# A change to a kernel

A Trainium2 kernel in raw Bass. Each change is traced through the code before it is run; then its result is given, and at the end why.

## The inputs

From the reference program:

~~~python
kernel_name = 'mk_decoder_preln_d1_seqx_r4_2e1123'
~~~

The reference program's inputs, by name, type and shape:

~~~text
x: float32 [32, 112, 256]
ctx_1024: float32 [32, 375, 256]
mask_BxSxS2_ik1: int32 [32, 112, 375]
L0_attn_norm1_w: float32 [256]
L0_attn_Wq: float32 [256, 256]
L0_attn_Wk: float32 [256, 256]
L0_attn_Wv: float32 [256, 256]
L0_attn_beta_w: float32 [256, 1]
L0_attn_beta_b: float32 [1]
L0_attn_Wo: float32 [256, 256]
L0_attn_alpha_logit: float32 [256]
L0_attn_norm2_w: float32 [256]
L0_attn_w_gate: float32 [256, 512]
L0_attn_w_up: float32 [256, 512]
L0_attn_w_down: float32 [512, 256]
L0_xattn_wq: float32 [256, 256]
L0_xattn_wk: float32 [256, 256]
L0_xattn_wv: float32 [256, 256]
L0_xattn_w_out: float32 [256, 256]
L0_ffn_gate_w: float32 [6, 256]
L0_ffn_gate_b: float32 [6]
L0_ffn_ew1: float32 [6, 256, 256]
L0_ffn_ew2: float32 [6, 256, 256]
L0_ffn_ew3: float32 [6, 256, 256]
L0_ffn_fc1: float32 [256, 256]
L0_ffn_fc2: float32 [256, 256]
L0_ffn_fc3: float32 [256, 256]
~~~

## The kernel

This version passes the check below. Parts that the changes do not touch are left out, as marked.

~~~python
from contextlib import ExitStack
import numpy as np
import concourse.bass as bass
from concourse import mybir
ALU = mybir.AluOpType
ACT = mybir.ActivationFunctionType
F32 = mybir.dt.float32
F32R = mybir.dt.float32r
BF16 = mybir.dt.bfloat16
I32 = mybir.dt.int32
AX = mybir.AxisListType.X
P = 128
B, T, D = 32, 112, 256
S2 = 375
HEADS, HD = 16, 16
FF = 512
NE, EW = 6, 256
GB = 4
G = B // GB
GT = GB * T
DC = D // P
FC = FF // P
KC = 3
KP = S2 // KC
S2E = S2 + 1
# ... lines 26 to 30 left out
BIG = float(2 ** 40)
ROWS = 3 * HD
STAGES = 4
RB = 3
ROUNDS = (B - 3) // RB
DENSE = (3, 7)
HPB = 4
# ... lines 38 to 55 left out
def decoder_layer(nc, io, out):
    with ExitStack() as ctx:
        def sb_in(scope):
            return lambda name, shape, dt=F32: scope.enter_context(nc.sbuf_tensor(name, shape, dt))
        def sem(name):
            return ctx.enter_context(nc.semaphore(name))
        sb = sb_in(ctx)
        psum = ctx.enter_context(nc.psum_tensor("psum", [P, 8, 512], F32))
        bank = [psum[:, i, :] for i in range(8)]
        x = sb("x_res", [T, B, D])
        ident = sb("ident_sb", [P, P])
        pcol = sb("pcol", [P, 4, DC])
        alpha = sb("alpha", [P, 2, DC])
        betab = sb("betab", [T, 2])
# ... lines 70 to 77 stand in the diff
        stats = sb("stats", [T, GB, 6])
        mv = sb("mv", [T, GB, 2])
        rs = sb("rs", [T, 2, GB])
        small = sb("small", [T, 6, GB])
        with ExitStack() as scope:
# ... lines 83 to 86 left out
            wparts = {}
# ... lines 88 to 113 left out
            for name, chunks, width in (("gate", DC, FF), ("up", DC, FF), ("down", FC, D)):
                wparts[name] = tuple(w1(f"w{name}_{part}", [P, chunks, width], F32R) for part in ("hi", "lo"))
            h2Thi = w1("h2Thi", [P, DC, GT], F32R)
            h2Tlo = w1("h2Tlo", [P, DC, GT], F32R)
            x1 = w1("x1", [T, GB, D])
            sg = w1("sg", [P, 2, GT])
            hid = w1("hid", [P, 2, GT])
            hidhi = w1("hidhi", [P, FC, GT], F32R)
# ... lines 122 to 130 stand in the diff
            h2 = w2("h2", [T, D])
            h2T = w2("h2T", [P, DC, T])
            qhi = w2("qhi", [P, DC, T], F32R)
            qlo = w2("qlo", [P, DC, T], F32R)
            khi = w2("khi", [P, DC, S2E], F32R)
            klo = w2("klo", [P, DC, S2E], F32R)
# ... lines 137 to 169 left out
        apart = {nc.gpsimd.engine: sem("pool_waited"), nc.vector.engine: sem("dve_waited")}
        names = """x_in0 x_in w_in2 router_in c_in c_in2 setup_pool setup_act setup_dve alpha_t alpha_d w_hi w_lo
            bn1 var1 rs1 xn1 h1 blog ht_ps ht_hi ht_lo q_ps k_ps v_ps q_sb va_sb v_scan tanh_b ksq kscale_a root_b kscale_b kscale_c kscale
            kt_sb kT_ps vt_ps kT_sb vt_sb gram_ps aq_ps negs cmask tri0a tri0 aT_sb
# ... lines 174 to 180 stand in the diff
        def cols(j, width=T):
            return slice(j * width, (j + 1) * width)
        def head(stack, hd):
            return stack[:, hd % (HEADS // DC), hd // (HEADS // DC)]
        def down_bank(e):
            return 0 if e < NE else 6
        def over_rows(mask):
            return masks[:, mask, :].unsqueeze(1).broadcast_to([T, GB, T])
        def wait_apart(eng, semaphore, value):
            eng.wait_ge(semaphore, value)
            eng.sem_inc(apart[eng.engine], 1)
        def ahead(t, par, rows):
            return t + (par + rows) // RB, (par + rows) % RB
        def filled(t):
            return t * 48 + 48
        def split_weights():
            pieces = []
            for name, arg, norm in (("q", "L0_attn_Wq", 0), ("k", "L0_attn_Wk", 0), ("v", "L0_attn_Wv", 0), ("o", "L0_attn_Wo", None),
                                    ("gate", "L0_attn_w_gate", 1), ("up", "L0_attn_w_up", 1)):
                src = io[arg].rearrange("(c p) n -> p c n", p=P)
                for n in range(src.shape[2] // D):
                    pieces.append((src[:, :, cols(n, D)], [w[:, :, cols(n, D)] for w in wparts[name]], norm))
# ... lines 203 to 212 stand in the diff
            return isinstance(b, int) and b == row
        @block.sync
        def _(sp):
            def load_x(g, done):
                sp.dma_start(x[:, g * GB:(g + 1) * GB, :], io["x"][g * GB:(g + 1) * GB].rearrange("b t d -> t b d")).then_inc(s[done], 16)
            def load_piece(k):
                if k >= STAGES:
                    sp.wait_ge(s["w_lo"], k - STAGES + 1)
                sp.dma_start(stage[:, k % STAGES], pieces[k][0]).then_inc(s[f"stage{k % STAGES}"], 16)
            load_x(0, "x_in0")
            for k in range(STAGES):
                load_piece(k)
            for g in range(1, G):
# ... lines 226 to 250 stand in the diff
                                                         (qst, qhi, 0, "q_hi", 1, "qst"), (qst, qhi, 1, "q_hi", 1, "qst"), (qst, qlo, 2, "q_lo", 1, "qst")):
                    sp.wait_ge(s2[ready], count * (b + 1))
                    dst = tile[par][r * HD:(r + 1) * HD]
                    sp.dma_start(dst.bitcast(F32), src[:].bitcast(F32)).then_inc(s2[f"{done}{par}"], 16)
            def spread_max(t, par):
                b = t * RB + par
                sp.wait_ge(s2["negm"], b + 1)
# ... lines 258 to 279 stand in the diff
            step(ROUNDS, 0, load=ROUNDS * RB + 3 < B)
            step(ROUNDS, 1, load=ROUNDS * RB + 4 < B)
# ... lines 282 to 288 stand in the diff
                sp.dma_start(out[bass.ds(g * GB, GB)].rearrange("b t d -> t b d"), x[:, bass.ds(g * GB, GB), :]).then_inc(s3["x_out"], 16)
            sp.wait_ge(s3["x_out"], 16 * G)
        @block.gpsimd
        def _(pool):
            pool.dma_start(betab[:, 0:1], io["L0_attn_beta_b"].partition_broadcast(T)).then_inc(s["c_in2"], 16)
            pool.dma_start(wbeta[:], io["beta_row"].partition_broadcast(T)).then_inc(s["c_in2"], 16)
            pool.dma_start(bjunk[:, 0], io["norm1_row"].partition_broadcast(T)).then_inc(s["c_in2"], 16)
            pool.dma_start(keep[:], io["keep"]).then_inc(s["c_in2"], 16)
            pool.dma_start(masks[:], io["masks"]).then_inc(s["c_in2"], 16)
            pool.dma_start(gateb[:], io["L0_ffn_gate_b"].partition_broadcast(T)).then_inc(s["c_in2"], 16)
# ... lines 299 to 301 left out
            def powers(g):
                pool.wait_ge(s["var1"], g + 1)
                nc.gpsimd.tensor_tensor(rs[:], rs[:], half[:, 0:1, :].broadcast_to([T, 2, GB]), op=ALU.pow).then_inc(s["rs1"], 1)
            def root_beta(g):
                wait_apart(pool, s["tanh_b"], g + 1)
                nc.gpsimd.tensor_scalar(small[:, 0], small[:, 0], 0.5, 0.5, ALU.mult, ALU.add).then_inc(s["kscale_a"], 1)
                pool.wait_ge(s["kscale_a"], g + 1)
                nc.gpsimd.tensor_tensor(small[:, 1], small[:, 0], half[:, 1, :], op=ALU.pow).then_inc(s["root_b"], 1)
            def add_attention(p):
                pool.wait_ge(s["x1_sb"], p + 1)
                nc.gpsimd.tensor_tensor(x[:, bass.ds(p * GB, GB), :], x[:, bass.ds(p * GB, GB), :], x1[:], op=ALU.add).then_inc(s["x_plus"], 1)
            def step(g, mlp=True, ahead=True):
                wait_apart(pool, s["ksq"], g + 1)
                nc.gpsimd.tensor_scalar(small[:, 2], small[:, 2], 1e-24, None, ALU.max).then_inc(s["kscale_b"], 1)
                pool.wait_ge(s["kscale_b"], g + 1)
                nc.gpsimd.tensor_tensor(small[:, 3], small[:, 2], half[:, 0, :], op=ALU.pow).then_inc(s["kscale_c"], 1)
                pool.wait_ge(s["kscale_c"], g + 1)
                pool.wait_ge(s["root_b"], g + 1)
                nc.gpsimd.tensor_tensor(small[:, 4], small[:, 3], small[:, 1], op=ALU.mult).then_inc(s["kscale"], 1)
                if mlp:
                    add_attention(g - 1)
                pool.wait_ge(s["negs"], g + 1)
                for n in range(len(LEVELS)):
                    nc.gpsimd.tensor_tensor(cT[:, n], negT[:], over_rows(M_BT + 1 + n), op=ALU.mult).then_inc(s["cmask"], 1)
                    if n == 1 and ahead:
                        powers(g + 1)
                if ahead:
                    root_beta(g + 1)
                wait_apart(pool, s["x1_sq"], g + 1)
                nc.gpsimd.tensor_scalar(small[:, 5], small[:, 5], 1.0 / D, RMS_EPS, ALU.mult, ALU.add).then_inc(s["rms_a"], 1)
                pool.wait_ge(s["rms_a"], g + 1)
                nc.gpsimd.tensor_tensor(small[:, 5], small[:, 5], half[:, 0, :], op=ALU.pow).then_inc(s["rms"], 1)
# ... lines 334 to 336 left out
            with pool.Fori(1, G - 1) as g:
                step(g)
            step(G - 1, ahead=False)
            add_attention(G - 1)
# ... lines 341 to 356 stand in the diff
            def step(t, par, power=True):
                mask_bias(*ahead(t, par, 2))
                if power:
                    rsqrt(*ahead(t, par, 3))
# ... lines 361 to 364 left out
            pool.wait_ge(s["x_mlp"], G)
            nc.gpsimd.memset(vaug[1][:], 1.0)
            nc.gpsimd.memset(vaug[2][:], 1.0).then_inc(s2["ready"], 1)
# ... lines 368 to 376 left out
            def rsqrt_group(g):
                pool.wait_ge(s3["stat"], g + 1)
                nc.gpsimd.tensor_tensor(rs[:, 0, :], rs[:, 0, :], half[:, 0, :], op=ALU.pow).then_inc(s3["rs"], 1)
            pool.wait_ge(s2["x_new"], B)
# ... lines 381 to 384 left out
            nc.gpsimd.tensor_tensor(rlo[:], router[:], rhi[:].bitcast(F32), op=ALU.subtract).then_inc(s3["r_lo"], 1)
            for k in range(3 * (NE + 1)):
                n = PIECES + k
                pool.wait_ge(s[f"stage{n % STAGES}"], 16 * (n // STAGES + 1))
                nc.gpsimd.tensor_copy(ehi[k % 3][:, k // 3], stage[:, n % STAGES]).then_inc(s3["w_hi"], 1)
                pool.wait_ge(s3["w_hi"], k + 1)
                nc.gpsimd.tensor_tensor(elo[k % 3][:, k // 3], stage[:, n % STAGES], ehi[k % 3][:, k // 3].bitcast(F32), op=ALU.subtract).then_inc(s3["w_lo"], 1)
# ... lines 392 to 396 left out
        def _(pe):
# ... lines 398 to 403 left out
            def split_products(to, pairs):
                pairs = list(pairs)
                products = [(st[a], mv[b]) for a, b in ((0, 0), (0, 1), (1, 0)) for st, mv in pairs]
                for n, (st, mv) in enumerate(products):
                    mm = pe.matmul(to, st, mv, start=n == 0, stop=n == len(products) - 1)
                return mm
            def weight_cols(name, m):
                return [tuple(w[:, c, cols(m, P)] for w in wparts[name]) for c in range(DC)]
            def token_cols(parts, j, chunks=DC):
                return [tuple(part[:, c, cols(j)] for part in parts) for c in range(chunks)]
            def chunks_of(parts, chunks=DC):
                return [tuple(part[:, c] for part in parts) for c in range(chunks)]
# ... lines 416 to 440 left out
            def gate_up(p, m, alone=False):
                if alone and m == 1:
                    pe.wait_ge(s["x_mlp"], p)
                elif alone and m >= 2:
                    pe.wait_ge(s["hid"], FC * p + m - 1)
                elif m == 0:
                    pe.wait_ge(s["h2t_lo"], p + 1)
                elif m == 1:
                    pe.wait_ge(s["negs"], p + 2)
                    pe.wait_ge(s["aT_sb"], p + 2)
                else:
                    pe.wait_ge(s["hid"], FC * p + m)
                for name, b0, done in (("gate", 0, "g_ps"), ("up", 1, "u_ps")):
                    split_products(bank[mlp_bank(m, alone) + b0][:, 0:GT], zip(weight_cols(name, m), chunks_of((h2Thi, h2Tlo)))).then_inc(s[done], 1)
# ... lines 455 to 477 left out
            def double(g, n, mlp):
                for u in range(2):
                    it = 2 * n + u
                    pe.wait_ge(s["cmask"], len(LEVELS) * g + n + 1)
                    if n == 0:
                        pe.wait_ge(s["tri0"], g + 1)
                        pe.wait_ge(s["vt_sb"], g + 1)
                        if mlp:
                            pe.wait_ge(s["hid"], FC * (g - 1) + 1)
# ... lines 487 to 520 left out
            def step(g, mlp=True, ahead=True):
                p = g - 1
                project_k1(g)
                project_v1(g)
                if mlp:
                    transpose_h2(p)
                keys_values(g)
                if mlp:
                    gate_up(p, 0)
                for n in range(len(LEVELS)):
                    double(g, n, mlp)
                    if mlp and n < FC - 1:
                        gate_up(p, n + 1)
                    if mlp and n == FC:
                        mlp_down(p)
                solve_values(g)
                if ahead:
                    transpose_h1(g + 1)
                attend(g)
                if ahead:
                    project_q1(g + 1)
                project_o(g)
            pe.wait_ge(s["w_lo"], READY["v"])
            transpose_h1(0)
            project_q1(0)
            pe.wait_ge(s["w_lo"], READY["down"])
            step(0, mlp=False)
# ... lines 548 to 564 stand in the diff
                pe.wait_ge(s2["k_lo"], DC * (f + 1))
                for c in range(DC):
                    mm = pe.transpose(bank[DENSE[1]][:, cols(c)], h2[:, cols(c, P)], ident[0:T, 0:T])
                mm.then_inc(s2["hT_ps"], 1)
            def project_q(t, par):
                f = t * RB + par
                pe.wait_ge(s2["hT_sb"], f + 1)
# ... lines 572 to 574 left out
                mm.then_inc(s2["q_ps"], 1)
            def project_v(t, par, part):
                f = t * RB + par
                if part == 0:
                    pe.wait_ge(s2["q_lo"], f + 1)
                elif isinstance(f, int) and f < 2:
                    pe.wait_ge(s2["k_lo"], DC * f + 1)
# ... lines 582 to 589 stand in the diff
                for hd in heads:
                    if hd == 0:
                        pe.wait_ge(s2[f"qst{par}"], filled(t))
                        pe.wait_ge(s2[f"kst{par}"], filled(t))
                        if not is_row(n, 0):
# ... lines 595 to 597 left out
                    pe.matmul(bank[4 + hd % 2][0:T, 0:S2E], head(qst[par][0:ROWS], hd), head(kst[par][0:ROWS], hd), start=True, stop=True).then_inc(s2["max_ps"], 1)
# ... lines 599 to 602 left out
            def mask_scores(t, par, q):
                b = t * RB + par
                if q == 0:
                    pe.wait_ge(s2["negm_in"], 16 * (b + 1))
                    pe.wait_ge(s2["flags"], b + 1)
                pe.wait_ge(s2["exp"], SLOTS * b + q + 1)
                flags = flagk[:, par, q // HPB, :].unsqueeze(1).broadcast_to([KP, HPB, T])
# ... lines 610 to 615 left out
            def weighted_values(t, par, q):
                b = t * RB + par
                c3 = q // HPB
# ... lines 619 to 627 left out
            def transpose_o(t, par):
                p = t * RB + par
                pe.wait_ge(s2["pv_sb"], p + 1)
                if isinstance(p, int) and p >= B - 3:
                    pe.wait_ge(s2["v_sb"], 2 * B)
                    pe.wait_ge(s2["x_new"], p)
                else:
                    pe.wait_ge(s2["k_lo"], DC * (p + 3) + 1)
# ... lines 636 to 650 left out
            def step(t, par, first=False, following=2):
                prev, nxt, far = ahead(t, par, -1), ahead(t, par, 1), ahead(t, par, 2)
                for q in range(SLOTS):
                    mask_scores(t, par, q)
                    score(t, par, q, 0)
                    if following >= 1 and q < HEADS // 2:
                        row_max(*nxt, (2 * q,))
                    score(t, par, q, 1)
                    if following >= 1 and q < HEADS // 2:
                        row_max(*nxt, (2 * q + 1,))
                    if q == 9 and following >= 2:
                        project_v(*far, 1)
                    score(t, par, q, 2)
                    if q >= 2:
                        weighted_values(t, par, q - 2)
                    elif not first:
                        weighted_values(*prev, SLOTS - 2 + q)
                    score(t, par, q, 3)
                    if q == 0 and following >= 2:
                        project_k(*far, 0)
                    if q == 1 and following >= 2:
                        project_k(*far, 1)
                    if q == 3 and not first:
                        transpose_o(*prev)
                    if q == 4 and following >= 2:
                        transpose_h(*far)
                    if q == 5 and not first:
                        transpose_on(*prev)
                    if q == 6 and following >= 2:
                        project_q(*far)
                    if q == 7 and not first:
                        project_out(*prev)
                    if q == 8 and following >= 1:
                        transpose_max(*nxt)
# ... lines 685 to 699 stand in the diff
            project_k(0, 1, 1)
            transpose_h(0, 1)
            project_q(0, 1)
            project_v(0, 1, 0)
            project_v(0, 1, 1)
            pe.wait_ge(s["x_mlp"], G)
            row_max(0, 0, range(HEADS))
            transpose_max(0, 0)
            pe.wait_ge(s2["ones_in"], 16 * RB)
# ... lines 709 to 722 left out
            def expand(g, e):
                for m in range(DC):
                    it = DC * e + m
                    for w, b0, done, left in ((0, 4, "g_ps", "silu"), (1, 6, "u_ps", "hid")):
                        if m == 0:
                            pe.wait_ge(s3["w_lo"], 3 * e + w + 1)
# ... lines 729 to 736 left out
            def contract(g, e):
                pe.wait_ge(s3["w_lo"], 3 * e + 3)
# ... lines 739 to 775 left out
        def _(act):
# ... lines 777 to 781 left out
            def high_weights(k):
                act.wait_ge(s[f"stage{k % STAGES}"], 16 * (k // STAGES + 1))
                (hi, _), norm = pieces[k][1:]
                if norm is None:
                    last = nc.scalar.copy(hi, stage[:, k % STAGES])
                else:
                    for c in range(DC):
                        last = nc.scalar.activation(hi[:, c], stage[:, k % STAGES, c], ACT.Copy, scale=pcol[:, norm, c:c + 1])
                last.then_inc(s["w_hi"], 1)
# ... lines 791 to 793 left out
            def copy_q1(g):
                act.wait_ge(s["q_ps"], g + 1)
                nc.scalar.copy(qT[:], psum[:, 2:4, 0:GT]).then_inc(s["q_sb"], 1)
            def high_h2(p):
                act.wait_ge(s["h2t_ps"], p + 1)
                nc.scalar.copy(h2Thi[:], psum[:, 6:8, 0:GT]).then_inc(s["h2t_hi"], 1)
            def silu1(p, m, alone=False):
                act.wait_ge(s["g_ps"], FC * p + m + 1)
                if m >= 2:
                    act.wait_ge(s["hid"], FC * p + m - 1)
                nc.scalar.activation(sg[:, m % 2], bank[mlp_bank(m, alone)][:, 0:GT], ACT.Silu).then_inc(s["silu"], 1)
            def high_hidden1(p, m):
                act.wait_ge(s["hid"], FC * p + m + 1)
                nc.scalar.copy(hidhi[:, m], hid[:, m % 2]).then_inc(s["hid_hi"], 1)
# ... lines 808 to 810 left out
            def step(g, mlp=True, ahead=True):
                p = g - 1
                act.wait_ge(s["k_ps"], g + 1)
# ... lines 814 to 823 left out
                act.wait_ge(s["v_ps"], g + 1)
# ... lines 825 to 830 left out
                nc.scalar.copy(kT[:], psum[:, 2:4, 0:GT]).then_inc(s["kT_sb"], 1)
# ... lines 832 to 835 left out
                for n in range(len(LEVELS)):
                    if mlp and n < FC:
                        silu1(p, n)
                    for u in range(2):
                        act.wait_ge(s["xps"], 2 * len(LEVELS) * g + 2 * n + u + 1)
                        nc.scalar.copy(xq[:, 2 * u:2 * u + 2], bank[6 + u][0:T, 0:2 * T]).then_inc(s["xsb"], 1)
# ... lines 842 to 846 left out
                nc.scalar.copy(y[:].rearrange("t (u j) d -> t u (j d)", u=2), psum[0:T, 0:2, :]).then_inc(s["y_sb"], 1)
# ... lines 848 to 850 left out
                nc.scalar.copy(oThi[:], psum[:, 6:8, 0:GT]).then_inc(s["oT_hi"], 1)
                if ahead:
                    copy_q1(g + 1)
                act.wait_ge(s["x1_sb"], g + 1)
                for j in range(GB):
                    last = nc.scalar.activation(kt[:, j], x1[:, j], ACT.Square, accum_out=small[:, 5, j:j + 1])
                last.then_inc(s["x1_sq"], 1)
# ... lines 858 to 864 stand in the diff
            act.wait_ge(s["setup_act"], 1)
            act.wait_ge(s["alpha_d"], 2)
            beta_tanh(0)
            copy_q1(0)
            step(0, mlp=False)
            step(1)
# ... lines 871 to 876 stand in the diff
                if m == 0 and not is_row(f, 0):
# ... lines 878 to 884 stand in the diff
            def high_q(t, par):
                act.wait_ge(s2["q_ps"], t * RB + par + 1)
                nc.scalar.copy(qhi[:], bank[DENSE[1]][:, 2 * T:4 * T]).then_inc(s2["q_hi"], 1)
            def copy_v(t, par, part):
                act.wait_ge(s2[("v01_ps", "v_ps")[part]], t * RB + par + 1)
                if part == 0:
                    nc.scalar.copy(vaug[par][:, 0:2, :, 0:HD], bank[DENSE[1]][0:KP, :].rearrange("k (c h d) -> k c h d", c=2, d=HD)).then_inc(s2["v_sb"], 1)
                else:
                    nc.scalar.copy(vaug[par][:, 2, :, 0:HD], bank[DENSE[0]][0:KP, 0:D].rearrange("k (h d) -> k h d", d=HD)).then_inc(s2["v_sb"], 1)
# ... lines 894 to 896 left out
            def exponentials(t, par, q):
# ... lines 898 to 900 left out
                nc.scalar.activation(pr[q % PROBS][:].rearrange("k i q -> k (i q)"), bank[q % 3][0:KP, 0:GT], ACT.Exp, scale=1.0 / HD ** 0.5).then_inc(s2["exp"], 1)
            def copy_pv(t, par):
                p = t * RB + par
                act.wait_ge(s2["pv_done"], SLOTS * (p + 1) + PROBS)
                nc.scalar.copy(pv[:], bank[6][:, 0:GT]).then_inc(s2["pv_sb"], 1)
# ... lines 906 to 912 stand in the diff
                    if q == 0 and following >= 2:
                        high_k(*far, 0)
                    if q == 1:
                        if not first:
                            copy_pv(*prev)
                        if following >= 2:
                            high_k(*far, 1)
                    if q == 4 and following >= 2:
                        copy_h(*far)
                    if q == 5 and not first:
                        copy_on(*prev)
                    if q == 6 and following >= 2:
                        high_q(*far)
                    if q == 8 and following >= 1:
                        negate_max(*nxt)
                    if q == 8 and following >= 2:
# ... lines 929 to 950 stand in the diff
            high_q(0, 1)
# ... lines 952 to 957 stand in the diff
            with act.Fori(1, ROUNDS) as t:
# ... lines 959 to 967 stand in the diff
                act.wait_ge(s3["ht_ps"], g + 1)
                if not (isinstance(g, int) and g == 0):
                    act.wait_ge(s3["u_ps"], HPG * g)
                nc.scalar.copy(h3hi[:], psum[:, 2:4, 0:GT]).then_inc(s3["ht_hi"], 1)
            def high_hidden(g, it):
# ... lines 973 to 976 left out
                nc.scalar.copy(hid3hi[:, e % 2, m], hid3[:, it % 2]).then_inc(s3["hid_hi"], 1)
# ... lines 978 to 990 left out
            act.wait_ge(s2["x_new"], B)
# ... lines 992 to 996 left out
        def _(dve):
            def group_stats(g, done):
                for j in range(GB):
                    nc.vector.bn_stats(out=stats[:, j], in_=x[:, bass.ds(g * GB + j, 1), :].rearrange("t a d -> t (a d)")).then_inc(done, 1)
# ... lines 1001 to 1005 left out
            def moments1(g):
# ... lines 1007 to 1010 left out
                nc.vector.tensor_scalar(rs[:, 1, :], mv[:, :, 1], 1.0 + RMS_EPS, LN_EPS * RMS_EPS, ALU.mult, ALU.add).then_inc(s["var1"], 1)
# ... lines 1012 to 1035 left out
            def low_weights(k):
                dve.wait_ge(s["w_hi"], k + 1)
                (hi, lo), norm = pieces[k][1:]
                raw = stage[:, k % STAGES]
                if norm is None:
                    last = nc.vector.tensor_tensor(lo, raw, hi.bitcast(F32), op=ALU.subtract)
                else:
                    for c in range(DC):
                        last = nc.vector.scalar_tensor_tensor(out=lo[:, c], in0=raw[:, c], scalar=pcol[:, norm, c:c + 1], in1=hi[:, c].bitcast(F32), op0=ALU.mult, op1=ALU.subtract)
                last.then_inc(s["w_lo"], 1)
# ... lines 1046 to 1067 left out
            def step(g, mlp=True, ahead=True):
# ... lines 1069 to 1079 left out
                nc.vector.tensor_tensor(neg[:], gram, over_rows(M_SLNEG), op=ALU.mult).then_inc(s["negs"], 1)
                dve.wait_ge(s["negs"], g + 1)
                nc.vector.tensor_tensor(tri[:], neg[:], over_rows(M_B1), op=ALU.mult)
                nc.vector.tensor_tensor(triT[:], negT[:], over_rows(M_BT), op=ALU.mult).then_inc(s["tri0a"], 1)
# ... lines 1084 to 1089 left out
                nc.vector.tensor_tensor(aT[:], bank[5][0:T, 0:GT].rearrange("s (j t) -> s j t", j=GB), over_rows(M_LE), op=ALU.mult).then_inc(s["aT_sb"], 1)
# ... lines 1091 to 1118 left out
                nc.vector.tensor_tensor(oTlo[:], psum[:, 6:8, 0:GT], oThi[:].bitcast(F32), op=ALU.subtract).then_inc(s["oT_lo"], 1)
# ... lines 1120 to 1133 left out
            for k in range(READY["v"]):
                low_weights(k)
            dve.wait_ge(s["alpha_t"], 1)
            nc.vector.tensor_scalar(alpha[:, 0], pcol[:, 3], 0.5, 0.5, ALU.mult, ALU.add)
            nc.vector.tensor_scalar(alpha[:, 1], pcol[:, 3], -0.5, 0.5, ALU.mult, ALU.add).then_inc(s["alpha_d"], 1)
# ... lines 1139 to 1145 stand in the diff
            for c in range(DC):
                last = nc.vector.tensor_scalar(decay[:, c], keep[:], alpha[:, 1, c:c + 1], None, ALU.mult)
            last.then_inc(s["alpha_d"], 1)
            nc.vector.tensor_tensor(wbeta[:], wbeta[:], bjunk[:, 0], op=ALU.mult).then_inc(s["setup_dve"], 1)
            wait_apart(dve, s["setup_dve"], 1)
# ... lines 1151 to 1153 left out
            dve.wait_ge(s["x_in"], 16 * (G - 1))
# ... lines 1155 to 1160 left out
            def normalise(t, par):
                b = t * RB + par
                nc.vector.bn_stats(out=stats[:, 0], in_=x_row(b)).then_inc(s2["bn"], 1)
                wait_apart(dve, s2["bn"], 2 * b + 1)
                nc.vector.bn_aggr(out=mv[:, 0], in_=stats[:, 0]).then_inc(s2["bn"], 1)
                dve.wait_ge(s2["bn"], 2 * b + 2)
                nc.vector.tensor_scalar(rs[:, 0, 0:1], mv[:, 0, 1:2], LN_EPS, None, ALU.add).then_inc(s2["stat"], 1)
                dve.wait_ge(s2["rs"], b + 1)
# ... lines 1169 to 1177 stand in the diff
            def maxima(t, par, heads):
                n = t * RB + par
                for hd in heads:
                    if hd == 0:
                        dve.wait_ge(s2["flags"], n + 1)
# ... lines 1183 to 1187 left out
            def normalise_heads(t, par):
# ... lines 1189 to 1193 left out
                nc.vector.tensor_tensor(on[:], o[:, :, 0:HD], rden[:].broadcast_to([T, HEADS, HD]), op=ALU.mult).then_inc(s2["on"], 1)
            def add_row(t, par):
                p = t * RB + par
                dve.wait_ge(s2["wo_ps"], p + 1)
                nc.vector.tensor_tensor(x_row(p), x_row(p), bank[DENSE[0]][0:T, 0:D], op=ALU.add).then_inc(s2["x_new"], 1)
            def step(t, par, first=False, following=2, norm=True):
                prev, nxt, far = ahead(t, par, -1), ahead(t, par, 1), ahead(t, par, 2)
                for q in range(SLOTS):
                    if following >= 1 and q < HEADS // 2:
                        maxima(*nxt, (2 * q, 2 * q + 1))
                    if q == 0 and following >= 2:
                        low_k(*far, 0)
                    if q == 1 and following >= 2:
                        low_k(*far, 1)
                    if q == 3 and not first:
                        normalise_heads(*prev)
                    if q == 6 and following >= 2:
                        low_q(*far)
# ... lines 1212 to 1237 stand in the diff
            with dve.Fori(1, ROUNDS) as t:
                for par in range(RB):
                    step(t, par)
            for par in range(RB):
                step(ROUNDS, par, norm=ROUNDS * RB + par + 3 < B)
            step(ROUNDS + 1, 0, following=1, norm=False)
# ... lines 1244 to 1246 left out
            def group_moments(g):
                group_stats(g, s3["bn"])
                nc.vector.tensor_scalar(rs[:, 0, :], mv[:, :, 1], LN_EPS, None, ALU.add).then_inc(s3["stat"], 1)
            def normalise_group(g):
                dve.wait_ge(s3["rs"], g + 1)
# ... lines 1252 to 1257 left out
            def low_h(g):
                dve.wait_ge(s3["ht_hi"], g + 1)
                nc.vector.tensor_tensor(h3lo[:], psum[:, 2:4, 0:GT], h3hi[:].bitcast(F32), op=ALU.subtract).then_inc(s3["ht_lo"], 1)
# ... lines 1261 to 1263 left out
            def gates(g):
# ... lines 1265 to 1278 left out
                nc.vector.scalar_tensor_tensor(out=gate[:], in0=rank[:], scalar=2.0, in1=prob[:], op0=ALU.is_lt, op1=ALU.mult).then_inc(s3["sel"], 1)
# ... lines 1280 to 1286 left out
                nc.vector.tensor_tensor(gate[:], gate[:], wsum[:].broadcast_to([T, GB, NE]), op=ALU.mult).then_inc(s3["gate"], 1)
                dve.wait_ge(s3["gate"], g + 1)
            def hidden(g, it):
# ... lines 1290 to 1293 left out
                nc.vector.tensor_tensor(hid3[:, it % 2], sg3[:, it % 2], bank[6 + it % 2][:, 0:GT], op=ALU.mult).then_inc(s3["hid"], 1)
            def low_hidden(g, it):
                e, m = it // DC, it % DC
                dve.wait_ge(s3["hid_hi"], HPG * g + it + 1)
                nc.vector.tensor_tensor(hid3lo[:, e % 2, m], hid3[:, it % 2], hid3hi[:, e % 2, m].bitcast(F32), op=ALU.subtract).then_inc(s3["hid_lo"], 1)
            def accumulate(g, e):
# ... lines 1300 to 1302 left out
                for j in range(GB):
                    row = x[:, bass.ds(g * GB + j, 1), :].rearrange("t a d -> t (a d)")
                    part = bank[down_bank(e) + j // 2][0:T, cols(j % 2, D)]
# ... lines 1306 to 1337 left out
def kernel(**inputs):
# ... lines 1339 to 1364 left out
    io = {n: nc.dram_tensor(f"in_{n}", a.shape, mybir.dt.from_np(a.dtype), kind="ExternalInput").ap() for n, a in arrays.items()}
# ... lines 1366 to 1369 left out
~~~

## The check

Each version is built for the chip and then run in the instruction-level simulator with its race detector on. The run must end, and the outputs must be finite and agree with the reference within bounds. A version can fail by a data race, a semaphore race, a deadlock, NaN or inf, wrong values, a read of memory that it has not written, or a refusal by the build. The simulator fills memory that was never written with NaN and refuses most reads of bytes that still belong to an earlier tile. The race detector takes semaphore waits and drains, with what follows from them, as order. Queue order serves between TensorE's matmuls and transposes, except in the row-tile case below; on another engine it does not order a compute instruction's write after an earlier compute instruction's read, whatever the distance. It also counts as data races, when nothing orders them, two engines on one PSUM bank and 32-partition quadrant, reads included; two matmuls from different row tiles of one tiling mode into one bank and quadrant; and two Pool instructions in which different Q7 cores both read or both write the same 16 partitions, the cores being counted from each operand's start partition. A wait on an engine's compute instruction covers its earlier compute instructions. Most reads of SBUF or PSUM bytes last written under another tensor's name are refused, padding included.

## Change 1, to the kernel above

~~~diff
--- before.py
+++ after.py
@@ -70,8 +70,6 @@
         gateb = sb("gateb", [T, NE])
         half = sb("neg_half", [T, 2, GB])
         xwq = sb("xwq_sb", [P, DC, D])
-        xwk = sb("xwk_sb", [P, DC, D])
-        xwv = sb("xwv_sb", [P, DC, D])
         xwo = sb("xwo_sb", [P, DC, D])
         router = sb("router_sb", [P, DC, NE])
         stage = sb("stage", [P, STAGES, DC, EW])
@@ -122,9 +120,13 @@
             hidlo = w1("hidlo", [P, FC, GT], F32R)
         with ExitStack() as scope:
             w2 = sb_in(scope)
-            ctxT = w2("ctxT", [P, RB, DC, S2])
-            maskq = w2("maskq", [T, RB, S2], I32)
-            maskk = w2("maskk", [KP, RB, KC, T], I32)
+            for name in ("xk", "xv"):
+                wparts[name] = tuple(w2(f"w{name}_{part}", [P, DC, D], F32R) for part in ("hi", "lo"))
+            ctxT = w2("ctxT", [P, DC, S2])
+            chi = w2("chi", [P, DC, S2E], F32R)
+            clo = w2("clo", [P, DC, S2E], F32R)
+            maskq = w2("maskq", [T, S2], I32)
+            maskk = w2("maskk", [KP, KC, T], I32)
             biasq = w2("biasq", [T, RB, S2])
             flagk = w2("flagk", [KP, RB, KC, T], BF16)
             negbig = w2("negbig", [KP, KP], BF16)
@@ -174,7 +176,7 @@
             xps xsb tps_t tps_tt tri_up triT_up y_ps y_sb oT_ps oT_hi oT_lo wo_ps x1_sb x1_sq rms_a rms x_plus h2_sb h2t_ps h2t_hi h2t_lo
             g_ps u_ps silu hid hid_hi hid_lo down_ps x_mlp""".split()
         s = {n: sem(n) for n in names + [f"stage{i}" for i in range(STAGES)]}
-        s2 = {n: sem("c_" + n) for n in """ones_in ctx0 ctx1 ctx2 ready bn flags stat rs h hT_ps hT_sb q_ps q_hi q_lo k_ps k_hi k_lo v01_ps v_ps v_sb qst0 qst1 qst2 kst0 kst1 kst2
+        s2 = {n: sem("c_" + n) for n in """ones_in ctx_in c_hi c_lo mask_in ready bn flags stat rs h hT_ps hT_sb q_ps q_hi q_lo k_ps k_hi k_lo v01_ps v_ps v_sb qst0 qst1 qst2 kst0 kst1 kst2
             max_ps smax mt_ps negm negm_in sc_ps exp pv_done pv_ps pv_sb ot_ps rden on onT_ps onT_sb wo_ps x_new""".split()}
         s3 = {n: sem("e_" + n) for n in """bn stat rs h ht_ps ht_hi ht_lo lg_ps logit ex prob cmp rank sel wsum gate g_ps u_ps silu hid hid_hi hid_lo d_ps x_new x_out r_hi r_lo w_hi w_lo""".split()}
         block = ctx.enter_context(nc.Block())
@@ -203,10 +205,12 @@
             src = io["L0_attn_w_down"].rearrange("(c p) n -> p c n", p=P)
             for n in range(FC // DC):
                 pieces.append((src[:, cols(n, DC)], [w[:, cols(n, DC)] for w in wparts["down"]], None))
+            for name, arg in (("xk", "xwk"), ("xv", "xwv")):
+                pieces.append((io[arg].rearrange("(c p) n -> p c n", p=P), [w[:] for w in wparts[name]], None))
             return pieces
         pieces = split_weights()
         PIECES = len(pieces)
-        READY = {"v": 3, "o": 4, "up": PIECES - FC // DC, "down": PIECES}
+        READY = {"v": 3, "o": 4, "down": PIECES - 2, "xk": PIECES - 1, "xv": PIECES}
         def mlp_bank(m, alone):
             return (4 if m % 2 else 0) if alone else (4 if m else 6)
         def is_row(b, row):
@@ -226,25 +230,29 @@
                 load_x(g, "x_in")
             for k in range(STAGES, PIECES):
                 load_piece(k)
-            for tile, name in ((xwq, "xwq"), (xwk, "xwk"), (xwv, "xwv"), (xwo, "xwo")):
+            for tile, name in ((xwq, "xwq"), (xwo, "xwo")):
                 sp.dma_start(tile[:], io[name].rearrange("(c p) n -> p c n", p=P)).then_inc(s["w_in2"], 16)
             sp.dma_start(router[:], io["router"].rearrange("(c p) n -> p c n", p=P)).then_inc(s["router_in"], 16)
             def load_expert(k):
                 n = PIECES + k
+                if n - STAGES < PIECES:
+                    sp.wait_ge(s["w_lo"], n - STAGES + 1)
+                else:
+                    sp.wait_ge(s3["w_lo"], k - STAGES + 1)
                 sp.dma_start(stage[:, n % STAGES], io[("e1", "e3", "e2")[k % 3]][k // 3].rearrange("(c p) n -> p c n", p=P)).then_inc(s[f"stage{n % STAGES}"], 16)
-            sp.wait_ge(s["w_lo"], PIECES)
-            for k in range(STAGES):
-                load_expert(k)
             sp.wait_ge(s["h2t_ps"], G)
             def load_context(t, par):
                 b = t * RB + par
-                if not isinstance(b, int) or b >= RB:
-                    sp.wait_ge(s2["v_ps"], b - RB + 1)
-                    sp.wait_ge(s2["flags"], b - RB + 1)
-                ready = s2[f"ctx{par}"]
-                sp.dma_start(ctxT[:, par], io["ctxT"][bass.ds(b, 1)].rearrange("a (c p) k -> p (a c) k", p=P)).then_inc(ready, 16)
-                sp.dma_start(maskq[:, par, :], io["mask"][bass.ds(b, 1)].rearrange("a q k -> (a q) k")).then_inc(ready, 16)
-                sp.dma_start(maskk[:, par], io["maskT"][bass.ds(b, 1)].rearrange("a (c p) q -> p (a c) q", p=KP)).then_inc(ready, 16)
+                if not is_row(b, 0):
+                    sp.wait_ge(s2["c_lo"], b)
+                sp.dma_start(ctxT[:], io["ctxT"][bass.ds(b, 1)].rearrange("a (c p) k -> p (a c) k", p=P)).then_inc(s2["ctx_in"], 16)
+            def load_masks(t, par):
+                b = t * RB + par
+                if not is_row(b, 0):
+                    sp.wait_ge(s2["flags"], b)
+                ready = s2["mask_in"]
+                sp.dma_start(maskq[:], io["mask"][bass.ds(b, 1)].rearrange("a q k -> (a q) k")).then_inc(ready, 16)
+                sp.dma_start(maskk[:], io["maskT"][bass.ds(b, 1)].rearrange("a (c p) q -> p (a c) q", p=KP)).then_inc(ready, 16)
             def spread_heads(t, par):
                 b = t * RB + par
                 for tile, src, r, ready, count, done in ((kst, khi, 0, "k_hi", DC, "kst"), (kst, khi, 2, "k_hi", DC, "kst"), (kst, klo, 1, "k_lo", DC, "kst"),
@@ -258,22 +266,29 @@
                 sp.dma_start(qst[par][ROWS:ROWS + 1].bitcast(F32), negm[:].bitcast(F32)).then_inc(s2["negm_in"], 16)
             def step(t, par, load=True, heads=True):
                 if load:
+                    load_masks(*ahead(t, par, 3))
                     load_context(*ahead(t, par, 3))
                 if heads:
                     spread_heads(*ahead(t, par, 2))
                 spread_max(*ahead(t, par, 1))
-            for par in range(RB):
-                load_context(0, par)
+            load_context(0, 0)
+            load_masks(0, 0)
             def load_ones(par):
                 sp.dma_start(kst[par][ROWS:ROWS + 1].bitcast(F32), ones[:].bitcast(F32)).then_inc(s2["ones_in"], 16)
             sp.wait_ge(s2["ready"], 1)
             load_ones(0)
+            load_context(0, 1)
+            load_masks(0, 1)
             spread_heads(0, 0)
             sp.wait_ge(s["x_mlp"], G)
             load_ones(1)
             load_ones(2)
+            load_context(0, 2)
+            load_masks(0, 2)
             spread_heads(0, 1)
             spread_max(0, 0)
+            for k in range(STAGES):
+                load_expert(k)
             with sp.Fori(0, ROUNDS) as t:
                 for par in range(RB):
                     step(t, par)
@@ -282,7 +297,6 @@
             step(ROUNDS, 2, load=False)
             step(ROUNDS + 1, 0, load=False, heads=False)
             for k in range(STAGES, 3 * (NE + 1)):
-                sp.wait_ge(s3["w_lo"], k - STAGES + 1)
                 load_expert(k)
             with sp.Fori(0, G) as g:
                 sp.wait_ge(s3["x_new"], (g + 1) * (NE + 1))
@@ -341,16 +355,16 @@
             pool.wait_ge(s["h2t_ps"], G)
             nc.gpsimd.memset(vaug[0][:], 1.0)
             nc.gpsimd.memset(ones[:].bitcast(F32), 1.0)
-            for part in (khi, klo):
+            for part in (chi, clo):
                 nc.gpsimd.memset(part[:, :, S2:S2E].bitcast(F32), 0.0)
             nc.gpsimd.tensor_scalar(negbig[:], ident[0:KP, 0:KP], -BIG, None, ALU.mult).then_inc(s2["ready"], 1)
             def mask_bias(t, par):
                 b = t * RB + par
                 if not isinstance(b, int) or b >= RB:
                     pool.wait_ge(s2["sc_ps"], SLOTS * (b - RB + 1))
-                wait_apart(pool, s2[f"ctx{par}"], filled(t))
-                nc.gpsimd.tensor_scalar(biasq[:, par, :], maskq[:, par, :], 1.0, -BIG, ALU.is_equal, ALU.mult)
-                nc.gpsimd.tensor_scalar(flagk[:, par], maskk[:, par], 1.0, None, ALU.is_equal).then_inc(s2["flags"], 1)
+                wait_apart(pool, s2["mask_in"], 32 * (b + 1))
+                nc.gpsimd.tensor_scalar(biasq[:, par, :], maskq[:], 1.0, -BIG, ALU.is_equal, ALU.mult)
+                nc.gpsimd.tensor_scalar(flagk[:, par], maskk[:], 1.0, None, ALU.is_equal).then_inc(s2["flags"], 1)
             def rsqrt(t, par):
                 pool.wait_ge(s2["stat"], t * RB + par + 1)
                 nc.gpsimd.tensor_tensor(rs[:, 0, 0:1], rs[:, 0, 0:1], half[:, 0, 0:1], op=ALU.pow).then_inc(s2["rs"], 1)
@@ -548,17 +562,15 @@
             with pe.Fori(1, G - 1) as g:
                 step(g)
             step(G - 1, ahead=False)
-            pe.wait_ge(s["w_in2"], 16 * 4)
+            pe.wait_ge(s["w_in2"], 16 * 2)
             pe.nop().then_inc(s2["pv_done"], PROBS)
             def project_k(t, par, m):
                 f = t * RB + par
                 if m == 0:
-                    pe.wait_ge(s2[f"ctx{par}"], filled(t))
+                    pe.wait_ge(s2["c_lo"], f + 1)
                     if not is_row(f, 0):
                         pe.wait_ge(s2["v_sb"], 2 * f)
-                for c in range(DC):
-                    mm = pe.matmul(bank[DENSE[m]][:, 0:S2], xwk[:, c, cols(m, P)], ctxT[:, par, c], start=c == 0, stop=c == DC - 1)
-                mm.then_inc(s2["k_ps"], 1)
+                split_products(bank[DENSE[m]][:, 0:S2E], zip(weight_cols("xk", m), chunks_of((chi, clo)))).then_inc(s2["k_ps"], 1)
             def transpose_h(t, par):
                 f = t * RB + par
                 pe.wait_ge(s2["h"], f + 1)
@@ -582,8 +594,8 @@
                 else:
                     pe.wait_ge(s2["x_new"], f - 2)
                 for c3 in ((0, 1), (2,))[part]:
-                    for c in range(DC):
-                        mm = pe.matmul(bank[DENSE[1 - part]][0:KP, cols(c3 % 2, D)], ctxT[:, par, c, cols(c3, KP)], xwv[:, c], start=c == 0, stop=c == DC - 1)
+                    keys = [(chi[:, c, cols(c3, KP)], clo[:, c, cols(c3, KP)]) for c in range(DC)]
+                    mm = split_products(bank[DENSE[1 - part]][0:KP, cols(c3 % 2, D)], zip(keys, chunks_of(wparts["xv"])))
                 mm.then_inc(s2[("v01_ps", "v_ps")[part]], 1)
             def row_max(t, par, heads):
                 n = t * RB + par
@@ -685,15 +697,16 @@
                     if q == 8 and following >= 2:
                         project_v(*far, 0)
             transpose_h2(G - 1)
+            gate_up(G - 1, 0, alone=True)
+            gate_up(G - 1, 1, alone=True)
+            pe.wait_ge(s["w_lo"], READY["xv"])
             project_k(0, 0, 0)
-            gate_up(G - 1, 0, alone=True)
+            gate_up(G - 1, 2, alone=True)
             project_k(0, 0, 1)
-            gate_up(G - 1, 1, alone=True)
+            gate_up(G - 1, 3, alone=True)
             transpose_h(0, 0)
             project_q(0, 0)
-            gate_up(G - 1, 2, alone=True)
             project_v(0, 0, 0)
-            gate_up(G - 1, 3, alone=True)
             project_v(0, 0, 1)
             mlp_down(G - 1)
             project_k(0, 1, 0)
@@ -858,7 +871,7 @@
             for k in range(READY["o"]):
                 high_weights(k)
             high_h1(0)
-            for k in range(READY["o"], PIECES):
+            for k in range(READY["o"], READY["down"]):
                 high_weights(k)
             act.wait_ge(s["c_in2"], 16 * 6)
             nc.scalar.mul(betab[:, 1:2], betab[:, 0:1], 0.5).then_inc(s["setup_act"], 1)
@@ -871,6 +884,12 @@
             with act.Fori(2, G - 1) as g:
                 step(g)
             step(G - 1, ahead=False)
+            def high_context(t, par):
+                f = t * RB + par
+                act.wait_ge(s2["ctx_in"], 16 * (f + 1))
+                if not is_row(f, 0):
+                    act.wait_ge(s2["v_ps"], f)
+                nc.scalar.copy(chi[:, :, 0:S2], ctxT[:]).then_inc(s2["c_hi"], 1)
             def high_k(t, par, m):
                 f = t * RB + par
                 act.wait_ge(s2["k_ps"], DC * f + m + 1)
@@ -878,7 +897,7 @@
                     before = ahead(t, par, -1)
                     act.wait_ge(s2[f"kst{before[1]}"], filled(before[0]))
                     act.wait_ge(s2[f"qst{before[1]}"], filled(before[0]))
-                nc.scalar.copy(khi[:, m, 0:S2], bank[DENSE[m]][:, 0:S2]).then_inc(s2["k_hi"], 1)
+                nc.scalar.copy(khi[:, m], bank[DENSE[m]][:, 0:S2E]).then_inc(s2["k_hi"], 1)
             def copy_h(t, par):
                 act.wait_ge(s2["hT_ps"], t * RB + par + 1)
                 nc.scalar.copy(h2T[:], bank[DENSE[1]][:, 0:2 * T]).then_inc(s2["hT_sb"], 1)
@@ -906,7 +925,7 @@
             def copy_on(t, par):
                 act.wait_ge(s2["onT_ps"], t * RB + par + 1)
                 nc.scalar.copy(onT[:], bank[DENSE[0]][:, 0:2 * T]).then_inc(s2["onT_sb"], 1)
-            def step(t, par, first=False, following=2):
+            def step(t, par, first=False, following=2, context=True):
                 prev, nxt, far = ahead(t, par, -1), ahead(t, par, 1), ahead(t, par, 2)
                 for q in range(SLOTS):
                     exponentials(t, par, q)
@@ -929,22 +948,28 @@
                         copy_v(*far, 0)
                     if q == 9 and following >= 2:
                         copy_v(*far, 1)
+                    if q == 10 and context:
+                        high_context(*ahead(t, par, 3))
             def last_mlp(m):
                 silu1(G - 1, m, alone=True)
                 high_hidden1(G - 1, m)
             act.nop().then_inc(s2["exp"], 3)
             high_h2(G - 1)
+            for k in range(READY["down"], PIECES):
+                high_weights(k)
+            act.wait_ge(s2["ready"], 1)
+            last_mlp(0)
+            high_context(0, 0)
+            last_mlp(1)
             high_k(0, 0, 0)
-            last_mlp(0)
+            last_mlp(2)
             high_k(0, 0, 1)
-            last_mlp(1)
+            last_mlp(3)
             copy_h(0, 0)
             high_q(0, 0)
-            last_mlp(2)
-            act.wait_ge(s2["ready"], 1)
             copy_v(0, 0, 0)
-            last_mlp(3)
             copy_v(0, 0, 1)
+            high_context(0, 1)
             high_k(0, 1, 0)
             high_k(0, 1, 1)
             copy_h(0, 1)
@@ -952,6 +977,7 @@
             act.wait_ge(s2["ready"], 2)
             copy_v(0, 1, 0)
             copy_v(0, 1, 1)
+            high_context(0, 2)
             negate_max(0, 0)
             for par in range(RB):
                 step(0, par, first=par == 0)
@@ -959,9 +985,9 @@
                 for par in range(RB):
                     step(t, par)
             for par in range(RB):
-                step(ROUNDS, par)
-            step(ROUNDS + 1, 0, following=1)
-            step(ROUNDS + 1, 1, following=0)
+                step(ROUNDS, par, context=ROUNDS * RB + par + 3 < B)
+            step(ROUNDS + 1, 0, following=1, context=False)
+            step(ROUNDS + 1, 1, following=0, context=False)
             copy_pv(ROUNDS + 1, 1)
             copy_on(ROUNDS + 1, 1)
             def high_h(g):
@@ -1139,7 +1165,7 @@
             norm_h1(0)
             low_weights(READY["v"])
             low_h1(0)
-            for k in range(READY["o"], PIECES):
+            for k in range(READY["o"], READY["down"]):
                 low_weights(k)
             dve.wait_ge(s["c_in2"], 16 * 6)
             dve.wait_ge(s["alpha_d"], 1)
@@ -1169,9 +1195,12 @@
                 if not is_row(b, 0):
                     dve.wait_ge(s2["hT_ps"], b)
                 nc.vector.tensor_scalar(h2[:], x_row(b), mv[:, 0, 0:1], rs[:, 0, 0:1], ALU.subtract, ALU.mult).then_inc(s2["h"], 1)
+            def low_context(t, par):
+                dve.wait_ge(s2["c_hi"], t * RB + par + 1)
+                nc.vector.tensor_tensor(clo[:, :, 0:S2], ctxT[:], chi[:, :, 0:S2].bitcast(F32), op=ALU.subtract).then_inc(s2["c_lo"], 1)
             def low_k(t, par, m):
                 dve.wait_ge(s2["k_hi"], DC * (t * RB + par) + m + 1)
-                nc.vector.tensor_tensor(klo[:, m, 0:S2], bank[DENSE[m]][:, 0:S2], khi[:, m, 0:S2].bitcast(F32), op=ALU.subtract).then_inc(s2["k_lo"], 1)
+                nc.vector.tensor_tensor(klo[:, m], bank[DENSE[m]][:, 0:S2E], khi[:, m].bitcast(F32), op=ALU.subtract).then_inc(s2["k_lo"], 1)
             def low_q(t, par):
                 dve.wait_ge(s2["q_hi"], t * RB + par + 1)
                 nc.vector.tensor_tensor(qlo[:], bank[DENSE[1]][:, 2 * T:4 * T].rearrange("p (m q) -> p m q", m=DC), qhi[:].bitcast(F32), op=ALU.subtract).then_inc(s2["q_lo"], 1)
@@ -1212,26 +1241,33 @@
                     if q == 7 and not first:
                         add_row(*prev)
                 if norm:
+                    low_context(*ahead(t, par, 3))
                     normalise(*ahead(t, par, 3))
             def last_mlp(m):
                 hidden1(G - 1, m, alone=True)
                 low_hidden1(G - 1, m)
             low_h2(G - 1)
+            for k in range(READY["down"], PIECES):
+                low_weights(k)
+            last_mlp(0)
+            dve.wait_ge(s2["ready"], 1)
+            low_context(0, 0)
             normalise(0, 0)
+            last_mlp(1)
             low_k(0, 0, 0)
-            last_mlp(0)
+            last_mlp(2)
             low_k(0, 0, 1)
-            last_mlp(1)
+            last_mlp(3)
             low_q(0, 0)
-            last_mlp(2)
             normalise(0, 1)
-            last_mlp(3)
             add_mlp(G - 1)
+            low_context(0, 1)
             for m in range(DC):
                 low_k(0, 1, m)
             low_q(0, 1)
             dve.wait_ge(s["x_mlp"], G)
             normalise(0, 2)
+            low_context(0, 2)
             maxima(0, 0, range(HEADS))
             for par in range(RB):
                 step(0, par, first=par == 0)
~~~

### Trace

1. Hunks in order.
 - Persistent `xwk`, `xwv` go.
 - The second scope gains `wxk_hi/lo`, `wxv_hi/lo`, `chi`, `clo`. `ctxT`, `maskq`, `maskk` fall from three slots to one.
 - Semaphores `ctx0..2` become `ctx_in`, `c_hi`, `c_lo`, `mask_in`.
 - `pieces` gains two entries and `READY` changes.
 - SP: `w_in2` has two loads, `load_expert` waits inside itself, and context and mask loads are split and reordered.
 - Pool: pads move to `chi`/`clo`; `mask_bias` waits on `mask_in`.
 - PE: `w_in2` wait is 32; `project_k`/`project_v` become split products; the prologue is reordered.
 - ACT and DVE: `high_context`, `low_context`, full-width `khi`/`klo`, late conversion of pieces 10 and 11.

2. Space. Persistent use falls by 2 × 2048 = 4096 bytes. The second scope adds 4 × 2048 + 2 × 3008 = 14208 and drops 6000 + 3000 + 2688 = 11688, so it grows by 2520. The total shrinks if this scope is the peak, so capacity raises no concern.

3. Piece counts. q, k, v, o give 4; gate and up give 2 each; down gives 2; xk and xv make `PIECES` 12. `READY["down"]` is 10, `xk` 11, `xv` 12. ACT and DVE first run through piece 9, so PE's `wait_ge(s["w_lo"], READY["down"])` is met without the late pieces. No printed line uses the dropped `READY["up"]`; whether an unseen one does is not visible.

4. Does the stage ring stay safe? SP loads piece 10 after `w_lo` 7 and piece 11 after 8, into slots 2 and 3. Experts 0 to 3 have n = 12 to 15 and wait for `w_lo` 9 to 12, the last reader of each slot. Expert 4 waits for `s3["w_lo"]` 1, as the removed line did. Stage semaphores reach 16·(n//4+1) in turn. The ring holds.

5. `wxk` and `wxv` lie over first-scope memory, written while the last MLP runs. Are old readers finished? ACT writes after `high_h2(G - 1)`, hence after `h2t_ps` G. PE raises that after `step(G - 1)`, so its attention reads are over; DVE's wait on `w_hi` inherits the order. The MLP's own live tensors are declared late in that scope. Tensors behind `maskk` move up about 2500 bytes against the first scope's tensors, and some are written before `x_mlp` G; the printed lines do not give the offsets (88 to 113 and 137 to 169 are left out), so no overlap can be shown or formally excluded.

6. Context ring. `load_context` waits `c_lo` ≥ b; `high_context` waits `ctx_in` 16(f+1); `low_context` waits `c_hi`. For b = 1 the DMA into the single `ctxT` waits for `c_lo` 1, raised after DVE read `ctxT`, and ACT's read precedes it through `c_hi`. Only one load is in flight, so 16 per row is unambiguous, in line with the Trainium skill's DMA page on one semaphore per in-flight slot.

7. Is `chi` overwritten while PE reads it? `high_context` for f waits `v_ps` ≥ f, which counts `project_v(f-1, 1)`, PE's last read of row f-1. DVE's earlier read of `chi` is behind PE's `c_lo` wait, and `clo` is written after `c_hi`. At row 0 the only earlier writer under the names `chi` and `clo` is Pool's pad memset; ACT and DVE wait for `ready` 1. PE reads pad column 375 after `c_lo` 1, which inherits `ready`. Those bytes were written under the names `chi` and `clo`.

8. `khi[:, m]` now takes all 376 columns from a bank that the matmul fills to `S2E`, and `klo` likewise, so the removed pad memsets are replaced; column 375 is 0. The rewrite still waits for the `kst`/`qst` DMAs of the row before.

9. Masks. `load_masks(b)` waits `flags` ≥ b, raised by the second Pool instruction, which covers the first. Two DMAs of 16 match `32 * (b + 1)`. `biasq` and `flagk` keep three slots behind `sc_ps`.

10. Can the prologue hang? SP's `load_context(0, 1)` needs `c_lo` 1: DVE's `low_context(0, 0)` follows `last_mlp(0)`, which needs `gate_up` 0, issued by PE before its `w_lo` 12 wait. That wait is met by ACT and DVE conversions placed before `last_mlp(0)`. PE's `project_k(0,0,0)`, gate 2, `project_k(0,0,1)`, gate 3 match ACT's and DVE's k 0, MLP 2, k 1, MLP 3. `transpose_h` needs both `low_k`, which precede. `mlp_down` and `add_mlp` need nothing that SP issues behind its `x_mlp` G wait. `low_context(0, 1)` follows `add_mlp`, with `v_ps` 1 already raised.
 `load_masks(0, 1)` needs Pool's `mask_bias(0, 0)`, and `load_masks(0, 2)` needs `mask_bias(0, 1)`. Their calls stand in left-out lines; the loop calls `mask_bias` two rows ahead, so rows 0 and 1 belong to the prologue. An early place, ahead of Pool's `x_mlp` G wait, closes no cycle, since SP issues `load_masks(0, 1)` before its own wait for `x_mlp` G.

11. A middle trip, row 10. SP loads masks 13 after `flags` 13, which is `mask_bias(12)`, which waits for the scores of row 9. It loads context 13 after `c_lo` 13, DVE's end of step 9. ACT at `q == 10` waits `ctx_in` for 13 and `v_ps` 13, which PE gives at q = 9 of step 10. DVE's closing `low_context(13)` follows, then `normalise(13)`, then Pool's `rsqrt(13)`. PE's `project_k(13)` at step 11 waits `c_lo` 14. Nothing SP needs for row 13 comes from step 11, so no cycle forms.

12. Last trips. With `ROUNDS` 9 the loops load to row 29; SP's steps 27 and 28 load 30 and 31. ACT's `context` and DVE's `norm` conditions are true for 30 and 31 and false for 32. `v_ps`, `c_hi`, `c_lo` each count 32 rows.

13. PE operands. Stationary `[128, 128]` or `[128, 125]`, moving 376 or 256 columns, inside a 512-column bank. `project_v` part 0 runs its two groups one after the other in bank 7, on disjoint columns; the second `start` clears only bits, as the Trainium skill's PSUM page says, and the first group is complete. Part 1 and k use bank 3 under the old `v_sb`, `k_lo` and `x_new` waits. The prologue's alone banks 0, 1, 4, 5 do not meet 3 and 7, and bank 7's `h2T` image is released by `h2t_lo` before `gate_up` 0.

14. Values. hi·hi + hi·lo + lo·hi approximates the fp32 product closely, as for q. `wxk` carries no norm, matching the raw weight used before.

15. Forecast. No fault is found in printed lines. The riskiest new access is ACT's write of `chi` over PE's reads, closed by `act.wait_ge(s2["v_ps"], f)`. What remains open is the shift of about 2500 bytes over live MLP memory, which could show as a race. A pass is expected.

Verdict before the run: it passes the check (chance of passing: 77 in 100).

### Result

The version passed the check.

## Why change 1 passed

A near version was refused by the build:

~~~text
AssertionError: ran out of SBUF while allocating tensor pv (dt.float32[128, 448]); need 1792B, have 192B (base=229152, top=229344)
  line 1404, in kernel: decoder_layer(nc, io, out)
  line 149, in decoder_layer: pv = w2("pv", [P, HPB * T])
  line 59, in <lambda>: return lambda name, shape, dt=F32: scope.enter_context(nc.sbuf_tensor(name, shape, dt))
~~~

From that version to this one (the hunks that bear on the fault; 6 others are left out):

~~~diff
--- before.py
+++ after.py
@@ -126,6 +126,6 @@
             chi = w2("chi", [P, DC, S2E], F32R)
             clo = w2("clo", [P, DC, S2E], F32R)
-            maskq = w2("maskq", [T, RB, S2], I32)
-            maskk = w2("maskk", [KP, RB, KC, T], I32)
+            maskq = w2("maskq", [T, S2], I32)
+            maskk = w2("maskk", [KP, KC, T], I32)
             biasq = w2("biasq", [T, RB, S2])
             flagk = w2("flagk", [KP, RB, KC, T], BF16)
@@ -251,9 +249,9 @@
             def load_masks(t, par):
                 b = t * RB + par
-                if not isinstance(b, int) or b >= RB:
-                    sp.wait_ge(s2["flags"], b - RB + 1)
-                ready = s2[f"mask_in{par}"]
-                sp.dma_start(maskq[:, par, :], io["mask"][bass.ds(b, 1)].rearrange("a q k -> (a q) k")).then_inc(ready, 16)
-                sp.dma_start(maskk[:, par], io["maskT"][bass.ds(b, 1)].rearrange("a (c p) q -> p (a c) q", p=KP)).then_inc(ready, 16)
+                if not is_row(b, 0):
+                    sp.wait_ge(s2["flags"], b)
+                ready = s2["mask_in"]
+                sp.dma_start(maskq[:], io["mask"][bass.ds(b, 1)].rearrange("a q k -> (a q) k")).then_inc(ready, 16)
+                sp.dma_start(maskk[:], io["maskT"][bass.ds(b, 1)].rearrange("a (c p) q -> p (a c) q", p=KP)).then_inc(ready, 16)
             def spread_heads(t, par):
                 b = t * RB + par
@@ -364,7 +363,7 @@
                 if not isinstance(b, int) or b >= RB:
                     pool.wait_ge(s2["sc_ps"], SLOTS * (b - RB + 1))
-                wait_apart(pool, s2[f"mask_in{par}"], masks_in(t))
-                nc.gpsimd.tensor_scalar(biasq[:, par, :], maskq[:, par, :], 1.0, -BIG, ALU.is_equal, ALU.mult)
-                nc.gpsimd.tensor_scalar(flagk[:, par], maskk[:, par], 1.0, None, ALU.is_equal).then_inc(s2["flags"], 1)
+                wait_apart(pool, s2["mask_in"], 32 * (b + 1))
+                nc.gpsimd.tensor_scalar(biasq[:, par, :], maskq[:], 1.0, -BIG, ALU.is_equal, ALU.mult)
+                nc.gpsimd.tensor_scalar(flagk[:, par], maskk[:], 1.0, None, ALU.is_equal).then_inc(s2["flags"], 1)
             def rsqrt(t, par):
                 pool.wait_ge(s2["stat"], t * RB + par + 1)
~~~

The change could most easily have broken on space. It adds four `wxk`/`wxv` tensors of 2048 bytes and `chi`/`clo` of 3008 each to the second scope: 14208 bytes. Dropping `xwk` and `xwv` returns 4096 and the single-slot `ctxT` 6000, which leaves 4112 to find.

`maskq = w2("maskq", [T, S2], I32)` and `maskk = w2("maskk", [KP, KC, T], I32)` find it, saving 3000 + 2688 = 5688. The net is 1576 bytes below the passing kernel.

The near version kept the `RB` slots in both. Its message says `pv` needs 1792B and has 192B, 1600 short. With 5688 returned, about 5880 stand before `pv` and about 4088 after it, any padding by the allocator not counted. The rule, that a scope's tensors must fit below the top, comes from the message (`top=229344`).

One mask slot is then kept safe by `sp.wait_ge(s2["flags"], b)`: row b's masks load only after Pool's second `tensor_scalar` of row b-1. `wait_apart(pool, s2["mask_in"], 32 * (b + 1))` needs both 16-count DMAs of each row, and one row's pair is in flight at a time. The near version's build stopped before any of its synchronisation ran, so what that wait prevents is not run.

On a chip. No chip run of this version is shown, and a pass in the simulator leaves that open.

The trace in hindsight. The forecast was right. Step 2 was right on space: its 14208, 11688 and 2520 recount correctly, though it set no total against the limit; the near message shows that without the two mask cuts `pv` was 1600 bytes short. Steps 6, 7 and 9 close the single-slot rings with the right waits.

A step is false. Step 13, "Part 1 and k use bank 3": `bank[DENSE[m]]` puts k's m = 1 in bank 7.

Step 5 rested on left-out lines for the memory laid over the first scope, and step 10 on unseen prologue calls of `mask_bias`. The pass settles both doubts for the checker: no race and no hang.

To carry over. When a change moves tensors into a nested scope and adds hi/lo copies, add up bytes returned and bytes added for that scope plus the persistent part. For each buffer cut to one slot, find the wait that holds the next load behind its last reader.
